# A change to a kernel

A Trainium2 kernel in raw Bass. Each change is traced through the code before it is run; then its result is given, and at the end why.

## The inputs

From the reference program:

~~~python
kernel_name = 'mk_macaron_d1_jaxref_r8_b32a26'
_drawn_inputs = setup_inputs
def setup_inputs(seed: int=0):
    np.random.seed(seed)
    _w = jnp.asarray
    def _L0_attn_setup():
        import jax, jax.numpy as jnp
        import numpy as np
        D_MODEL = 256
        N_HEADS = 16
        HEAD_DIM = D_MODEL // N_HEADS
        ROPE_THETA = 10000.0
        BATCH = 2
        SEQ_LEN = 256
        def _apply_rope(x):
            S = x.shape[2]
            inv_freq = 1.0 / ROPE_THETA ** (jnp.arange(0, HEAD_DIM, 2, dtype=jnp.float32) / HEAD_DIM)
            t = jnp.arange(S, dtype=jnp.float32)
            freqs = jnp.outer(t, inv_freq)
            cos = jnp.cos(freqs)
            sin = jnp.sin(freqs)
            x1 = x[..., 0::2]
            x2 = x[..., 1::2]
            rot = jnp.stack([x1 * cos - x2 * sin, x1 * sin + x2 * cos], axis=-1)
            return rot.reshape(x.shape)
        key = jax.random.key(seed)
        ks = jax.random.split(key, 5)
        scale = 1.0 / np.sqrt(D_MODEL)
        x = jax.random.normal(ks[0], (BATCH, SEQ_LEN, D_MODEL), dtype=jnp.float32)
        Wq = jax.random.normal(ks[1], (D_MODEL, D_MODEL), dtype=jnp.float32) * scale
        Wk = jax.random.normal(ks[2], (D_MODEL, D_MODEL), dtype=jnp.float32) * scale
        Wv = jax.random.normal(ks[3], (D_MODEL, D_MODEL), dtype=jnp.float32) * scale
        Wo = jax.random.normal(ks[4], (D_MODEL, D_MODEL), dtype=jnp.float32) * scale
        return {'x': x, 'Wq': Wq, 'Wk': Wk, 'Wv': Wv, 'Wo': Wo}
    _L0_attn_in = _L0_attn_setup()
    def _L0_ffn_setup():
        import jax, jax.numpy as jnp
        import numpy as np
        EPS = 1e-08
        def _bit_quant(w):
            scale = jnp.maximum(jnp.mean(jnp.abs(w)), EPS)
            w_ternary = jnp.clip(jnp.round(w / scale), -1.0, 1.0)
            return w + jax.lax.stop_gradient(w_ternary - w)
        key = jax.random.key(seed)
        k = jax.random.split(key, 5)
        emb, dff = (256, 1024)
        B, S = (4, 256)
        x = jax.random.normal(k[0], (B, S, emb), dtype=jnp.float32)
        w1 = jax.random.normal(k[1], (dff, emb), dtype=jnp.float32) * 0.02
        b1 = jax.random.normal(k[2], (dff,), dtype=jnp.float32) * 0.02
        w2 = jax.random.normal(k[3], (emb, dff), dtype=jnp.float32) * 0.02
        b2 = jax.random.normal(k[4], (emb,), dtype=jnp.float32) * 0.02
        return {'x': x, 'w1': w1, 'b1': b1, 'w2': w2, 'b2': b2}
    _L0_ffn_in = _L0_ffn_setup()
    _d = {'L0_attn_x': _L0_attn_in['x'], 'L0_attn_Wq': _L0_attn_in['Wq'], 'L0_attn_Wk': _L0_attn_in['Wk'], 'L0_attn_Wv': _L0_attn_in['Wv'], 'L0_attn_Wo': _L0_attn_in['Wo'], 'L0_ffn_w1': _L0_ffn_in['w1'], 'L0_ffn_b1': _L0_ffn_in['b1'], 'L0_ffn_w2': _L0_ffn_in['w2'], 'L0_ffn_b2': _L0_ffn_in['b2']}
    _x0 = _d['L0_attn_x']
    _d['L0_attn_x'] = jax.random.normal(jax.random.fold_in(jax.random.key(seed), 1), (16, 256, 256), dtype=_x0.dtype)
    del _x0
    return _d
def setup_inputs(seed=0):
    import zlib
    import numpy as np
    out = dict(_drawn_inputs(seed))
    spreads = {}
    factors = {'L0_attn_Wq': 8.0,
     'L0_attn_Wk': 8.0,
     'L0_attn_Wv': 8.0,
     'L0_attn_Wo': 8.0,
     'L0_ffn_b1': 8.0,
     'L0_ffn_b2': 200.0}
    for name, (base, spread) in spreads.items():
        noise = np.random.default_rng([zlib.crc32(name.encode()), seed]).standard_normal(out[name].shape)
        drawn = base * np.exp(spread * noise) if base else spread * noise
        out[name] = jnp.asarray(drawn.astype(out[name].dtype))
    for name, factor in factors.items():
        out[name] = (out[name] * factor).astype(out[name].dtype)
    return out
~~~

## The kernel

This version passes the check below. Parts that the changes do not touch are left out, as marked.

~~~python
import concourse.bass as bass
from concourse import mybir
from contextlib import ExitStack
import numpy as np
F32 = mybir.dt.float32
F32R = mybir.dt.float32r
BF16 = mybir.dt.bfloat16
ALU = mybir.AluOpType
ACT = mybir.ActivationFunctionType
AX = mybir.AxisListType
P = 128
BATCH, SEQ, D, F, HEADS = 16, 256, 256, 1024, 16
HD = D // HEADS
KC = D // P
FC = F // P
TILES = BATCH * SEQ // P
CT = 4
CHUNKS = TILES // CT
LAST = CHUNKS - 1
CN = CT * P
QT = SEQ // P
GROUPS = HEADS // 4
BY_ACT = (0, 2, 4)
BY_DVE = (1, 3, 5, 6, 7)
LN_EPS = 1e-5
QUANT_EPS = 1e-8
MASKED = -1e30
PARTS = 3
SPLIT = 6 * HD
ROWS = SPLIT + PARTS
def macaron_kernel(nc, x, w1t, b1, w2t, b2, wqk, wv, wo, rope_cos, rope_sin, out):
    ctx = ExitStack()
    with ctx:
        def sb(name, shape, dt=F32):
            return ctx.enter_context(nc.sbuf_tensor(name, shape, dt))
        def bank(name):
            return ctx.enter_context(nc.psum_tensor(name, [P, 512], F32))
        def sem(name):
            return ctx.enter_context(nc.semaphore(name))
        banks = [bank(f"bank{i}") for i in range(8)]
        scratch = nc.dram_tensor("qk_parts", (BATCH, PARTS, 4, HD, 8, SEQ), BF16, kind="Internal").ap()
        res = sb("res", [P, TILES, D])
        w1q = sb("w1q", [P, KC, F], F32R)
        w2q = sb("w2q", [P, FC, D], F32R)
        b1c = sb("b1c", [P, FC])
        b2h = sb("b2h", [P, D])
        wqk_hi, wqk_lo = sb("wqk_hi", [P, KC, 2 * D], F32R), sb("wqk_lo", [P, KC, 2 * D], F32R)
        wv_hi, wv_lo = sb("wv_hi", [P, KC, D], F32R), sb("wv_lo", [P, KC, D], F32R)
        wo_hi, wo_lo = sb("wo_hi", [P, KC, D], F32R), sb("wo_lo", [P, KC, D], F32R)
        cos_t = sb("cos_t", [P, QT, HD])
        sin_t = sb("sin_t", [P, QT, 2, HD // 2])
        ident = sb("ident", [P, P])
        ident_b = sb("ident_b", [P, P], BF16)
        mask_qk = sb("mask_qk", [P, 4, P], BF16)
# ... lines 55 to 72 left out
        bias_in, attw_in, x_in = sem("bias_in"), sem("attw_in"), sem("x_in")
# ... lines 74 to 83 left out
        def normaliser(pool, step, done, n, tiles):
            t = slice(0, tiles)
            mean_e, mean_o = stats[:, t, 1], stats[:, t, 4]
            pool.tensor_tensor(both[:, t, :], stats[:, t, 1:3], stats[:, t, 4:6], ALU.add).then_inc(step, 1)
            pool.tensor_tensor(apart[:, t], mean_e, mean_o, ALU.subtract).then_inc(step, 1)
            pool.wait_ge(step, 5 * n + 2)
            pool.tensor_tensor(apart[:, t], apart[:, t], apart[:, t], ALU.mult).then_inc(step, 1)
            pool.tensor_scalar(variance[:, t], both[:, t, 1], 4.0 / D, 4.0 * LN_EPS, ALU.mult, ALU.add).then_inc(step, 1)
            pool.tensor_scalar(mean[:, t], both[:, t, 0], 0.5, None, ALU.mult)
            pool.wait_ge(step, 5 * n + 4)
# ... lines 94 to 98 left out
        def moments(pool, n):
            pool.wait_ge(ln_stat, CT * n + CT)
            normaliser(pool, ln_mom, ln_rstd, n, CT)
        def ln_stats(c):
            for t in range(CT):
                nc.vector.bn_stats(stats[:, t, :], res[:, CT * c + t, :]).then_inc(ln_stat, 1)
        def ln_apply(dve, c, n):
            dve.wait_ge(ln_rstd, 2 * n + 2)
            for t in range(CT):
                nc.vector.tensor_scalar(xn[:, t, :], res[:, CT * c + t, :], mean[:, t:t + 1], rstd[:, t:t + 1],
                                        ALU.subtract, ALU.mult).then_inc(xn_ready, 1)
        def transpose_x(pe, n):
            pe.wait_ge(xn_ready, CT * n + CT)
            pe.wait_ge(xt_lo_s, KC * n)
            for k in range(KC):
                for t in range(CT):
                    last = nc.tensor.transpose(banks[k][:, t * P:(t + 1) * P], xn[:, t, k * P:(k + 1) * P], ident[:])
                last.then_inc(xt_ps, 1)
        def round_xt(act, n):
            for k in range(KC):
                act.wait_ge(xt_ps, KC * n + k + 1)
                nc.scalar.copy(xt_hi[:, k, :], banks[k][:]).then_inc(xt_hi_s, 1)
        def split_xt(dve, n):
            for k in range(KC):
# ... lines 123 to 139 left out
        def feed_forward(phase):
# ... lines 141 to 143 left out
            with nc.sbuf_tensor(f"g{phase}", [P, FC, CN], F32) as g, \
                    nc.sbuf_tensor(f"g_hi{phase}", [P, FC, CN], F32R) as g_hi, \
                    nc.sbuf_tensor(f"g_lo{phase}", [P, FC, CN], F32R) as g_lo, ExitStack() as staging:
                if phase == 0:
                    def st(name, shape):
                        return staging.enter_context(nc.sbuf_tensor(name, shape, F32))
# ... lines 150 to 155 left out
                def threshold(m):
                    nc.vector.wait_ge(s_mean, m + 1)
                    nc.vector.tensor_scalar(thr[:, m, 0:1], y_bank[m][:, 0:1], QUANT_EPS, 0.5, ALU.max, ALU.mult).then_inc(s_thr, 1)
                    nc.vector.wait_ge(s_thr, 2 * m + 1)
                    nc.vector.tensor_scalar(thr[:, m, 1:2], thr[:, m, 0:1], -1.0, None, ALU.mult).then_inc(s_thr, 1)
                @block.sync
                def _(sp):
                    if phase == 0:
                        def load_x(c):
                            sp.dma_start(res[:, bass.ts(c, CT), :], x[bass.ts(c, CN), :].rearrange("(t p) d -> p t d", p=P))\
                              .then_inc(x_in, 16)
                        load_x(0)
                        for k in range(2):
                            sp.dma_start(w1f[:, k, :], w1t[k * P:(k + 1) * P, :]).then_inc(w1_in[k], 16)
                        w2v = w2t.rearrange("(c p) f -> p c f", p=P)
                        for k in range(2):
                            sp.dma_start(w2f[:, 4 * k:4 * k + 4, :], w2v[:, 4 * k:4 * k + 4, :]).then_inc(w2_in, 16)
                        for _, _, full, src in att_weights:
                            sp.dma_start(full[:], src.rearrange("(c p) f -> p c f", p=P)).then_inc(attw_in, 16)
                        sp.dma_start(cos_t[:], rope_cos.rearrange("(c p) f -> p c f", p=P)).then_inc(attw_in, 16)
                        sp.dma_start(sin_t[:], rope_sin.rearrange("(c p) a f -> p c a f", p=P)).then_inc(attw_in, 16)
                        with sp.Fori(1, CHUNKS) as c:
                            sp.wait_ge(x_in, 16 * c)
                            load_x(c)
                        sp.wait_ge(attw_in, 80)
                    else:
                        with sp.Fori(0, CHUNKS) as c:
                            sp.wait_ge(y_done, CT * (base + c) + CT + 2)
                            sp.dma_start(out[bass.ts(c, CN), :].rearrange("(t p) d -> p t d", p=P), res[:, bass.ts(c, CT), :])\
                              .then_inc(out_s, 16)
                        sp.wait_ge(out_s, 16 * CHUNKS)
                @block.gpsimd
                def _(pool):
                    if phase == 0:
                        constants(pool)
                        moments(pool, 0)
                        pool.wait_ge(bias_in, 32)
                        pool.tensor_scalar(b2h[:], b2f[:], 0.5, None, ALU.mult).then_inc(b2_ready, 1)
                        pool.wait_ge(s_thr, 4)
                        for k in range(4):
                            pool.tensor_scalar(tern[1][:, k * 512:(k + 1) * 512], raw[1][:, k * 512:(k + 1) * 512],
                                               thr[:, 1, 1:2], None, ALU.is_lt).then_inc(s_low, 1)
                        pool.wait_ge(b2_ready, 1)
                    def residual(c):
                        pool.wait_ge(xn_ready, CT * (norm + c) + CT)
                        pool.tensor_tensor(res[:, bass.ts(c, CT), :], res[:, bass.ts(c, CT), :],
                                           b2h[:].unsqueeze(1).broadcast_to([P, CT, D]), ALU.add).then_inc(xb_ready, 1)
                    residual(0)
                    with pool.Fori(1, CHUNKS) as c:
                        moments(pool, c + norm)
                        residual(c)
                    if phase == 0:
                        moments(pool, CHUNKS)
                        for n, (hi, lo, full, _) in enumerate(att_weights):
                            pool.wait_ge(s_whi, n + 1)
                            pool.tensor_tensor(lo[:], full[:], hi[:].bitcast(F32), ALU.subtract).then_inc(s_wlo, 1)
                        pool.wait_ge(s_wlo, len(att_weights))
                @block.vector
                def _(dve):
                    if phase == 0:
# ... lines 216 to 222 left out
                        dve.wait_ge(s_fold, 2)
                        nc.vector.tensor_reduce(wtot[:, 0:1], wsum[:], AX.X, ALU.add).then_inc(s_tot, 1)
                        ln_apply(dve, 0, 0)
                        threshold(0)
                        for half in range(2):
                            f = slice(half * F // 2, (half + 1) * F // 2)
                            if half == 0:
                                dve.wait_ge(s_thr, 2)
                            nc.vector.tensor_scalar(w1q[:, :, f], w1f[:, :, f], thr[:, 0, 1:2], None, ALU.is_lt).then_inc(s_low1, 1)
                            dve.wait_ge(s_low1, half + 1)
                            nc.vector.scalar_tensor_tensor(w1q[:, :, f], w1f[:, :, f], thr[:, 0, 0:1], w1q[:, :, f].bitcast(F32),
                                                           ALU.is_gt, ALU.subtract).then_inc(s_quant, 1)
                            if half == 0:
                                split_xt(dve, 0)
                                dve.wait_ge(s_fold2, 4)
                                nc.vector.tensor_reduce(wtot[:, 1:2], wsum2[:], AX.X, ALU.add).then_inc(s_tot, 1)
                        threshold(1)
                    def low_part(gc, f):
                        if f in BY_ACT:
                            dve.wait_ge(ghi_act, len(BY_ACT) * gc + BY_ACT.index(f) + 1)
                        else:
                            dve.wait_ge(ghi_s, len(BY_DVE) * gc + BY_DVE.index(f) + 1)
                        nc.vector.tensor_tensor(g_lo[:, f, :], g[:, f, :], g_hi[:, f, :].bitcast(F32), ALU.subtract)\
                          .then_inc(glo_s, 1)
# ... lines 247 to 252 left out
                    def chunk(c, following):
# ... lines 254 to 259 left out
                        for f in range(FC):
                            if f in BY_DVE:
                                dve.wait_ge(g_ready, 4 + FC * gc + f + 1)
                                nc.vector.tensor_copy(g_hi[:, f, :], g[:, f, :]).then_inc(ghi_s, 1)
                            if f > 0:
                                if first and f % 2 == 1:
# ... lines 266 to 284 left out
                def _(act):
                    act.preload_act_table(ACT.Gelu)
                    if phase == 0:
                        act.sem_inc(g_ready, 4)
                        with nc.allow_non_contiguous_dma(reason="b1 is 4 KiB in all"):
                            act.dma_start(b1c[:], b1.rearrange("(c p) -> p c", p=P)).then_inc(bias_in, 16)
                        act.dma_start(b2f[:], b2.partition_broadcast(P)).then_inc(bias_in, 16)
                    def chunk(c, more):
                        gc = c + base
                        for f in range(FC):
                            act.wait_ge(h_ready, FC * gc + f + 1)
                            nc.scalar.activation(g[:, f, :], h_bank[f % 4][:], ACT.Gelu, bias=b1c[:, f:f + 1]).then_inc(g_ready, 1)
                            if f - 1 in BY_ACT:
                                act.wait_ge(g_ready, 4 + FC * gc + f)
                                nc.scalar.copy(g_hi[:, f - 1, :], g[:, f - 1, :]).then_inc(ghi_act, 1)
                        if more:
                            round_xt(act, c + norm + 1)
                    if phase == 0:
                        act.wait_ge(w2_in, 32)
                        for k in range(4):
                            nc.scalar.activation(g[:, k, :], raw[1][:, k * 512:(k + 1) * 512], ACT.Abs,
                                                 accum_out=wsum2[:, k:k + 1]).then_inc(s_fold2, 1)
                        round_xt(act, 0)
                        act.wait_ge(attw_in, 80)
                        for hi, _, full, _ in att_weights:
                            nc.scalar.copy(hi[:], full[:]).then_inc(s_whi, 1)
                        act.wait_ge(bias_in, 32)
                        act.wait_ge(s_fold2, 4)
                    with act.Fori(0, LAST) as c:
                        chunk(c, True)
                    chunk(LAST, phase == 0)
# ... lines 316 to 360 left out
        with nc.sbuf_tensor("v_all", [P, TILES, D], F32) as v_all, ExitStack() as heads:
            q6, k6 = ([heads.enter_context(nc.sbuf_tensor(f"{n}6_{p}", [ROWS, HEADS, SEQ], BF16)) for p in range(2)] for n in "qk")
            v_pad = [heads.enter_context(nc.sbuf_tensor(f"v_pad{p}", [P, QT, HEADS, 32], F32)) for p in range(2)]
# ... lines 364 to 369 left out
Q_RUNS = ((0, 0, 2), (2, 0, 3), (5, 0, 1))
K_RUNS = ((0, 0, 3), (3, 0, 1), (4, 0, 2))
LOADS = 16 * (len(Q_RUNS) + len(K_RUNS))
def load_heads(sp, scratch, q6, k6, loaded, at, par, half):
    heads = slice(8 * half, 8 * half + 8)
    for buf, qk, runs in ((q6, 0, Q_RUNS), (k6, 1, K_RUNS)):
        for slot, part, n in runs:
            sp.dma_start(buf[par][slot * HD:(slot + n) * HD, heads, :].rearrange("r h s -> r (h s)"),
                         scratch[at, part:part + n, 2 * qk + half].rearrange("a d h s -> (a d) (h s)")
                         if n == 1 else scratch[at, part:part + n, 2 * qk + half].rearrange("a d h s -> a d (h s)"))\
              .then_inc(loaded[par][half], 16)
def project(nc, sem, banks, scratch, res, v_all, wqk_hi, wqk_lo, wv_hi, wv_lo, cos_t, sin_t, ident, ident_b,
            stats, normaliser, mean, rstd, xn, xt_hi, xt_lo, q6, k6, v_pad, loaded, pad_cols, ones_rows):
    (stat_s, mom_s, rstd_s, xn_s, xt_ps, hi_s, lo_s, qk_ready, v_ready, rope_s, rot_s, top_s,
     rest_s, mid_s, low_s, parts_ps, parts_sb, stored, v_done, ones_in) = (sem("qkv_" + n) for n in (
        "stat", "mom", "rstd", "xn", "xt_ps", "hi", "lo", "qk_ready", "v_ready", "rope", "rot", "top",
        "rest", "mid", "low", "parts_ps", "parts_sb", "stored", "v_done", "ones_in"))
    xt_bank, qk_bank, v_bank, part_bank = banks[0], banks[1:3], banks[3:5], banks[5:8]
    PAIRS = BATCH // 2
    def steady(eng, body):
        for b in range(2):
            body(b, b, 0)
        with eng.Fori(1, PAIRS - 2) as i:
            for k in range(2):
                body(2 * i + k, k, i)
        for b in range(BATCH - 4, BATCH):
            body(b, b % 2, b // 2)
    def known(b, least, most):
        return not isinstance(b, int) or least <= b <= most
    with nc.sbuf_tensor("by_cos", [P, QT, 2 * D], F32) as by_cos, nc.sbuf_tensor("by_sin", [P, QT, 2 * D], F32) as by_sin, \
            nc.sbuf_tensor("rot", [P, QT, 2 * D], F32) as rot, nc.sbuf_tensor("rest", [P, QT, 2 * D], F32) as rest, \
            nc.sbuf_tensor("parts", [P, QT, PARTS, 2 * D], BF16) as parts, \
            nc.sbuf_tensor("parts_t", [P, PARTS, 4, SEQ], BF16) as parts_t, nc.Block() as block:
        xt = [(xt_hi[:, :, k * SEQ:(k + 1) * SEQ], xt_lo[:, :, k * SEQ:(k + 1) * SEQ]) for k in range(2)]
        xt_view = xt_bank[:].rearrange("p (k n) -> p k n", k=KC)
        @block.vector
        def _(dve):
            def statistics(pair):
                for t in range(CT):
                    nc.vector.bn_stats(stats[:, t, :], res[:, CT * pair + t, :]).then_inc(stat_s, 1)
            def normalise(pair):
                dve.wait_ge(rstd_s, 2 * pair)
                for t in range(CT):
                    nc.vector.tensor_scalar(xn[:, t, :], res[:, CT * pair + t, :], mean[:, t:t + 1], rstd[:, t:t + 1],
                                            ALU.subtract, ALU.mult).then_inc(xn_s, 1)
            def low_xt(b, par):
                dve.wait_ge(hi_s, b - 1)
                nc.vector.tensor_tensor(xt[par][1], xt_view, xt[par][0].bitcast(F32), ALU.subtract).then_inc(lo_s, 1)
            def take_rest(b):
                for t in range(QT):
                    dve.wait_ge(top_s, QT * b + t + 1)
                    nc.vector.tensor_tensor(rest[:, t, :], rot[:, t, :], parts[:, t, 0, :], ALU.subtract).then_inc(rest_s, 1)
            def rotate(b):
                for t in range(QT):
                    dve.wait_ge(qk_ready, QT * b + t + 1)
                    nc.vector.tensor_tensor(by_cos[:, t, :].rearrange("p (a d h) -> p a d h", a=4, h=8),
                                            qk_bank[t][:].rearrange("p (a d h) -> p a d h", a=4, h=8),
                                            cos_t[:, t, :].unsqueeze(1).unsqueeze(3).broadcast_to([P, 4, HD, 8]), ALU.mult)
                    q = qk_bank[t][:].rearrange("p (a d e h) -> p a d e h", a=4, e=2, h=8)
                    s = by_sin[:, t, :].rearrange("p (a d e h) -> p a d e h", a=4, e=2, h=8)
                    for e in range(2):
                        last = nc.vector.tensor_tensor(s[:, :, :, e, :], q[:, :, :, 1 - e, :],
                                                       sin_t[:, t, e, :].unsqueeze(1).unsqueeze(3).broadcast_to([P, 4, HD // 2, 8]),
                                                       ALU.mult)
                    last.then_inc(rope_s, 1)
            def body(b, par, pair):
                if known(b, 1, BATCH):
                    take_rest(b - 1)
                if known(b, 1, BATCH - 2):
                    low_xt(b + 1, 1 - par)
                rotate(b)
                if par == 0 and known(b, 0, BATCH - 4):
                    normalise(pair + 1)
                if par == 1 and known(b, 0, BATCH - 5):
                    statistics(pair + 2)
            statistics(1)
            steady(dve, body)
            take_rest(BATCH - 1)
        @block.gpsimd
        def _(pool):
            def moments(pair):
                pool.wait_ge(stat_s, CT * pair)
                normaliser(pool, mom_s, rstd_s, pair - 1, CT)
            def low(b):
                for t in range(QT):
                    pool.wait_ge(mid_s, QT * b + t + 1)
                    pool.tensor_tensor(parts[:, t, 2, :], rest[:, t, :], parts[:, t, 1, :], ALU.subtract).then_inc(low_s, 1)
            def body(b, par, pair):
                if known(b, 1, BATCH):
                    low(b - 1)
                for t in range(QT):
                    pool.wait_ge(rope_s, QT * b + t + 1)
                    pool.tensor_tensor(rot[:, t, :], by_cos[:, t, :], by_sin[:, t, :], ALU.add).then_inc(rot_s, 1)
                if par == 1 and known(b, 0, BATCH - 5):
                    moments(pair + 2)
            moments(1)
            steady(pool, body)
            low(BATCH - 1)
        @block.scalar
        def _(act):
            def round_xt(b, par):
                act.wait_ge(xt_ps, b - 1)
                nc.scalar.copy(xt[par][0], xt_view).then_inc(hi_s, 1)
            def middle(b):
                for t in range(QT):
                    act.wait_ge(rest_s, QT * b + t + 1)
                    nc.scalar.copy(parts[:, t, 1, :], rest[:, t, :]).then_inc(mid_s, 1)
            def evacuate(b):
                act.wait_ge(stored, 16 * b)
                for j in range(PARTS):
                    act.wait_ge(parts_ps, PARTS * b + j + 1)
                    nc.scalar.copy(parts_t[:, j, :, :].rearrange("p a s -> p (a s)"), part_bank[j][:].bitcast(BF16))\
                      .then_inc(parts_sb, 1)
            def body(b, par, pair):
                if known(b, 1, BATCH - 2):
                    round_xt(b + 1, 1 - par)
                if known(b, 1, BATCH):
                    middle(b - 1)
                for t in range(QT):
                    act.wait_ge(v_ready, QT * b + t + 1)
                    nc.scalar.copy(v_all[:, QT * b + t, :], v_bank[t][:, 0:D]).then_inc(v_done, 1)
                if known(b, 1, BATCH):
                    evacuate(b - 1)
                for t in range(QT):
                    act.wait_ge(rot_s, QT * b + t + 1)
                    nc.scalar.copy(parts[:, t, 0, :], rot[:, t, :]).then_inc(top_s, 1)
            for p in range(2):
                nc.scalar.copy(v_pad[p][:, :, :, HD:2 * HD],
                               pad_cols[:].unsqueeze(1).unsqueeze(1).broadcast_to([P, QT, HEADS, HD]))
            steady(act, body)
            middle(BATCH - 1)
            evacuate(BATCH - 1)
        @block.tensor
        def _(pe):
            def transpose_x(b, par):
                pe.wait_ge(xn_s, 2 * (b - par))
                if known(b, 3, BATCH):
                    pe.wait_ge(lo_s, b - 2)
                for k in range(KC):
                    for t in range(QT):
                        last = nc.tensor.transpose(xt_bank[:, k * SEQ + t * P:k * SEQ + (t + 1) * P],
                                                   xn[:, QT * par + t, k * P:(k + 1) * P], ident[:])
                last.then_inc(xt_ps, 1)
            def transpose_parts(b):
                for j in range(PARTS):
                    pe.wait_ge((top_s, mid_s, low_s)[j], QT * b + QT)
                    if known(b, 1, BATCH):
                        pe.wait_ge(parts_sb, PARTS * (b - 1) + j + 1)
                    view = part_bank[j][:].bitcast(BF16).rearrange("p (a s) -> p a s", a=4)
                    for t in range(QT):
                        for a in range(4):
                            last = nc.tensor.transpose(view[:, a, t * P:(t + 1) * P], parts[:, t, j, a * P:(a + 1) * P], ident_b[:])
                    last.then_inc(parts_ps, 1)
            passes = [(k, a, w) for a, w in ((0, 0), (0, 1), (1, 0)) for k in range(KC)]
            def body(b, par, pair):
                if known(b, 2, BATCH - 2):
                    transpose_x(b + 1, 1 - par)
                if known(b, 2, BATCH):
                    pe.wait_ge(hi_s, b - 1)
                    pe.wait_ge(lo_s, b - 1)
                for t in range(QT):
                    for o, w_hi, w_lo, ready, used in ((qk_bank[t][:], wqk_hi, wqk_lo, qk_ready, rope_s),
                                                       (v_bank[t][:, 0:D], wv_hi, wv_lo, v_ready, v_done)):
                        if known(b, 1, BATCH):
                            pe.wait_ge(used, QT * b - QT + t + 1)
                        for n, (k, a, w) in enumerate(passes):
                            last = nc.tensor.matmul(o, xt[par][a][:, k, t * P:(t + 1) * P], (w_hi, w_lo)[w][:, k, :],
                                                    start=n == 0, stop=n == len(passes) - 1)
                        last.then_inc(ready, 1)
                if isinstance(b, int) and b == 1:
                    transpose_x(2, 0)
                if known(b, 1, BATCH):
                    transpose_parts(b - 1)
            steady(pe, body)
            transpose_parts(BATCH - 1)
        @block.sync
        def _(sp):
            def store(b):
                sp.wait_ge(parts_sb, PARTS * b + PARTS)
                sp.dma_start(scratch[b].rearrange("j a d h s -> (d h) (j a) s"),
                             parts_t[:].rearrange("p j a s -> p (j a) s")).then_inc(stored, 16)
            for p in range(2):
                sp.dma_start(k6[p][SPLIT:ROWS, :, :], ones_rows[:].unsqueeze(1).broadcast_to([PARTS, HEADS, SEQ])).then_inc(ones_in, 16)
            sp.wait_ge(ones_in, 32)
            store(0)
            store(1)
            sp.wait_ge(stored, 32)
            for n in range(4):
                load_heads(sp, scratch, q6, k6, loaded, n // 2, n // 2, n % 2)
                store(2 + n)
            with sp.Fori(6, BATCH) as b:
                store(b)
            sp.wait_ge(stored, 16 * BATCH)
def attend(nc, sem, banks, scratch, res, v_all, wo_hi, wo_lo, ident, ident_b, mask_qk, mask_kq, q6, k6, v_pad, loaded,
           following, moments, ln_stats, ln_apply, transpose_x, round_xt, split_xt):
    U = 3 * GROUPS
    HALF = HEADS // 2
# ... lines 567 to 572 left out
    with ExitStack() as ctx:
        def sb(name, shape, dt=F32):
            return ctx.enter_context(nc.sbuf_tensor(name, shape, dt))
# ... lines 576 to 585 left out
        block = ctx.enter_context(nc.Block())
# ... lines 587 to 635 left out
        def nothing(*_):
            pass
        @block.sync
        def _(sp):
            def T(b, g, u):
                if u == 2 and g % 2 == 1 and b.refill:
                    sp.wait_ge(t_ready, U * b.at + 3 * g + 3)
                    load_heads(sp, scratch, q6, k6, loaded, b.at + 2, b.par, g // 2)
            def MT(b, half):
                sp.wait_ge(mt_sb, 2 * b.at + half + 1)
                for j in range(PARTS):
                    sp.dma_start(q6[b.par][SPLIT + j:SPLIT + j + 1, HALF * half:HALF * half + HALF, :],
                                 mt[half][j * HALF:(j + 1) * HALF, :]).then_inc(m_loaded[b.par][half], 16)
            schedule(nothing, T, nothing, MT, nothing, nothing, nothing, nothing, nothing, sp.Fori)
        @block.gpsimd
        def _(pool):
            def pad(b):
                pool.tensor_copy(v_pad[b.par][:, :, :, 0:HD],
                                 v_all[:, bass.ts(b.at, QT), :].rearrange("p t (h e) -> p t h e", e=HD)).then_inc(vp_ready, 1)
            def MAX(b, half):
                n = 5 * (2 * b.at + half)
                pool.wait_ge(s_done, U * b.at + 6 * half + 6)
                pool.tensor_tensor(neg[:], zero[:], mx[:, half, :, :], ALU.subtract).then_inc(max_s, 1)
                if b.second or half:
                    pool.wait_ge(mt_ps, 2 * b.at + half)
                pool.tensor_tensor(m_parts[:, :, 0, :], zero[:], mx[:, half, :, :], ALU.subtract).then_inc(max_s, 1)
                pool.wait_ge(max_s, n + 2)
                pool.tensor_tensor(neg_rest[:], neg[:], m_parts[:, :, 0, :], ALU.subtract).then_inc(max_s, 1)
                pool.wait_ge(max_s, n + 3)
                pool.tensor_tensor(m_parts[:, :, 1, :], neg_rest[:], zero[:], ALU.add).then_inc(max_s, 1)
                pool.wait_ge(max_s, n + 4)
                pool.tensor_tensor(m_parts[:, :, 2, :], neg_rest[:], m_parts[:, :, 1, :], ALU.subtract).then_inc(max_s, 1)
            def PV(b, g):
                if g == GROUPS - 1 and b.refill:
                    pool.wait_ge(pv_done, GROUPS * b.at + GROUPS)
                    pad(b + 2)
            def NEXT(g):
                if g == 0:
                    moments(pool, following)
            pool.memset(m_parts[:], 0.0).then_inc(zeroed, 1)
            pool.wait_ge(zeroed, 1)
            pool.memset(zero[:], 0.0).then_inc(zeroed, 1)
            pool.wait_ge(zeroed, 2)
            for p in range(2):
                pad(Batch(p, p))
            schedule(nothing, nothing, MAX, nothing, PV, nothing, nothing, nothing, NEXT, pool.Fori)
# ... lines 682 to 724 left out
        def _(act):
            def T(b, g, u):
                if u == 0 and (b.second or g >= 2):
                    act.wait_ge(pv_done, GROUPS * b.at + g - 1)
                act.wait_ge(t_ready, U * b.at + 3 * g + u + 1)
                nc.scalar.activation(probs[g % 2][:, 512 * u:512 * u + 512], t_ring[(3 * g + u) % 2][:], ACT.Exp, scale=0.25)\
                  .then_inc(t_done, 1)
            def PV(b, g):
                act.wait_ge(pv_done, GROUPS * b.at + g + 1)
                if b.second or g >= 2:
                    act.wait_ge(turned, GROUPS * b.at + g - 1)
                nc.scalar.copy(o_sb[g % 2][:], o_bank[g % 2][:, 0:SEQ]).then_inc(o_copied, 1)
            def MT(b, half):
                act.wait_ge(mt_ps, 2 * b.at + half + 1)
                if b.second:
                    act.wait_ge(m_loaded[1 - b.par][half], 48 * b.before)
                nc.scalar.copy(mt[half][:], turn_bank[0:PARTS * HALF, 0:SEQ // 2].bitcast(BF16)).then_inc(mt_sb, 1)
            def ANT(b):
                act.wait_ge(att_ps, b.at + 1)
                nc.scalar.copy(att_hi[:].rearrange("p k s -> p (k s)"), out_bank[:]).then_inc(att_hi_s, 1)
            def NEXT(g):
                if g == 3:
                    round_xt(act, following)
            act.preload_act_table(ACT.Exp)
            schedule(nothing, T, nothing, MT, PV, nothing, ANT, nothing, NEXT, act.Fori)
        @block.tensor
        def _(pe):
# ... lines 752 to 811 left out
            def OT(b, g):
# ... lines 813 to 821 left out
                last.then_inc(turned, 1)
            def MT(b, half):
                pe.wait_ge(max_s, 10 * b.at + 5 * half + 5)
                if b.second:
                    pe.wait_ge(normed, GROUPS * (b.at - 1) + 2 * half)
                elif half:
                    pe.wait_ge(mt_sb, 1)
# ... lines 829 to 854 left out
class Batch:
    def __init__(self, at, par):
        self.at, self.par = at, par
    def __add__(self, n):
        return Batch(self.at + n, (self.par + n) % 2)
    def __sub__(self, n):
        return Batch(self.at - n, (self.par - n) % 2)
    @property
    def known(self):
        return isinstance(self.at, int)
    @property
# ... lines 866 to 871 left out
    last = property(lambda self: self.known and self.at == BATCH - 1)
# ... lines 873 to 875 left out
def kernel(**inputs):
# ... lines 877 to 880 left out
    angle = np.outer(np.arange(SEQ, dtype=np.float32), freq).astype(np.float32)
    cos, sin = np.cos(angle), np.sin(angle)
    def by_row(w):
        return np.asarray(w).T.reshape(D, 2, 8, HD).transpose(0, 1, 3, 2).reshape(D, D)
    arrays = {
        "x": inputs["L0_attn_x"].reshape(BATCH * SEQ, D),
        "w1t": inputs["L0_ffn_w1"].T,
# ... lines 888 to 890 left out
        "wqk": np.concatenate([by_row(inputs["L0_attn_Wq"]), by_row(inputs["L0_attn_Wk"])], axis=1),
        "wv": inputs["L0_attn_Wv"].T,
        "wo": inputs["L0_attn_Wo"].T,
        "rope_cos": np.repeat(cos, 2, axis=1),
        "rope_sin": np.stack([-sin, sin], axis=1),
    }
    arrays = {n: np.ascontiguousarray(a) for n, a in arrays.items()}
    args = [nc.dram_tensor(n, a.shape, mybir.dt.from_np(a.dtype), kind="ExternalInput").ap() for n, a in arrays.items()]
    out = nc.dram_tensor("out", (BATCH * SEQ, D), F32, kind="ExternalOutput").ap()
# ... lines 900 to 903 left out
~~~

## The check

Each version is built for the chip and then run in the instruction-level simulator with its race detector on. The run must end, and the outputs must be finite and agree with the reference within bounds. A version can fail by a data race, a semaphore race, a deadlock, NaN or inf, wrong values, a read of memory that it has not written, or a refusal by the build. The simulator fills memory that was never written with NaN and refuses most reads of bytes that still belong to an earlier tile. The race detector takes semaphore waits and drains, with what follows from them, as order. Queue order serves between TensorE's matmuls and transposes, except in the row-tile case below; on another engine it does not order a compute instruction's write after an earlier compute instruction's read, whatever the distance. It also counts as data races, when nothing orders them, two engines on one PSUM bank and 32-partition quadrant, reads included; two matmuls from different row tiles of one tiling mode into one bank and quadrant; and two Pool instructions in which different Q7 cores both read or both write the same 16 partitions, the cores being counted from each operand's start partition. A wait on an engine's compute instruction covers its earlier compute instructions. Most reads of SBUF or PSUM bytes last written under another tensor's name are refused, padding included.

## Change 1, to the kernel above

~~~diff
--- before.py
+++ after.py
@@ -38,7 +38,7 @@
         def sem(name):
             return ctx.enter_context(nc.semaphore(name))
         banks = [bank(f"bank{i}") for i in range(8)]
-        scratch = nc.dram_tensor("qk_parts", (BATCH, PARTS, 4, HD, 8, SEQ), BF16, kind="Internal").ap()
+        scratch = nc.dram_tensor("qk_parts", (BATCH, PARTS, 2, 2, HD // 2, HEADS, SEQ), BF16, kind="Internal").ap()
         res = sb("res", [P, TILES, D])
         w1q = sb("w1q", [P, KC, F], F32R)
         w2q = sb("w2q", [P, FC, D], F32R)
@@ -47,8 +47,8 @@
         wqk_hi, wqk_lo = sb("wqk_hi", [P, KC, 2 * D], F32R), sb("wqk_lo", [P, KC, 2 * D], F32R)
         wv_hi, wv_lo = sb("wv_hi", [P, KC, D], F32R), sb("wv_lo", [P, KC, D], F32R)
         wo_hi, wo_lo = sb("wo_hi", [P, KC, D], F32R), sb("wo_lo", [P, KC, D], F32R)
-        cos_t = sb("cos_t", [P, QT, HD])
-        sin_t = sb("sin_t", [P, QT, 2, HD // 2])
+        cos_t = sb("cos_t", [P, SEQ])
+        sin_t = sb("sin_t", [P, 2, SEQ])
         ident = sb("ident", [P, P])
         ident_b = sb("ident_b", [P, P], BF16)
         mask_qk = sb("mask_qk", [P, 4, P], BF16)
@@ -172,8 +172,8 @@
                             sp.dma_start(w2f[:, 4 * k:4 * k + 4, :], w2v[:, 4 * k:4 * k + 4, :]).then_inc(w2_in, 16)
                         for _, _, full, src in att_weights:
                             sp.dma_start(full[:], src.rearrange("(c p) f -> p c f", p=P)).then_inc(attw_in, 16)
-                        sp.dma_start(cos_t[:], rope_cos.rearrange("(c p) f -> p c f", p=P)).then_inc(attw_in, 16)
-                        sp.dma_start(sin_t[:], rope_sin.rearrange("(c p) a f -> p c a f", p=P)).then_inc(attw_in, 16)
+                        sp.dma_start(cos_t[:], rope_cos).then_inc(attw_in, 16)
+                        sp.dma_start(sin_t[:], rope_sin).then_inc(attw_in, 16)
                         with sp.Fori(1, CHUNKS) as c:
                             sp.wait_ge(x_in, 16 * c)
                             load_x(c)
@@ -375,16 +375,16 @@
     for buf, qk, runs in ((q6, 0, Q_RUNS), (k6, 1, K_RUNS)):
         for slot, part, n in runs:
             sp.dma_start(buf[par][slot * HD:(slot + n) * HD, heads, :].rearrange("r h s -> r (h s)"),
-                         scratch[at, part:part + n, 2 * qk + half].rearrange("a d h s -> (a d) (h s)")
-                         if n == 1 else scratch[at, part:part + n, 2 * qk + half].rearrange("a d h s -> a d (h s)"))\
+                         scratch[at, part:part + n, qk, :, :, heads, :].rearrange("a e d h s -> (a e d) (h s)")
+                         if n == 1 else scratch[at, part:part + n, qk, :, :, heads, :].rearrange("a e d h s -> a (e d) (h s)"))\
               .then_inc(loaded[par][half], 16)
 def project(nc, sem, banks, scratch, res, v_all, wqk_hi, wqk_lo, wv_hi, wv_lo, cos_t, sin_t, ident, ident_b,
             stats, normaliser, mean, rstd, xn, xt_hi, xt_lo, q6, k6, v_pad, loaded, pad_cols, ones_rows):
     (stat_s, mom_s, rstd_s, xn_s, xt_ps, hi_s, lo_s, qk_ready, v_ready, rope_s, rot_s, top_s,
-     rest_s, mid_s, low_s, parts_ps, parts_sb, stored, v_done, ones_in) = (sem("qkv_" + n) for n in (
+     rest_s, mid_s, low_s, stored, v_done, ones_in) = (sem("qkv_" + n) for n in (
         "stat", "mom", "rstd", "xn", "xt_ps", "hi", "lo", "qk_ready", "v_ready", "rope", "rot", "top",
-        "rest", "mid", "low", "parts_ps", "parts_sb", "stored", "v_done", "ones_in"))
-    xt_bank, qk_bank, v_bank, part_bank = banks[0], banks[1:3], banks[3:5], banks[5:8]
+        "rest", "mid", "low", "stored", "v_done", "ones_in"))
+    xt_bank, qk_bank, v_bank = banks[0], (banks[1:3], banks[3:5]), banks[5:7]
     PAIRS = BATCH // 2
     def steady(eng, body):
         for b in range(2):
@@ -396,10 +396,12 @@
             body(b, b % 2, b // 2)
     def known(b, least, most):
         return not isinstance(b, int) or least <= b <= most
-    with nc.sbuf_tensor("by_cos", [P, QT, 2 * D], F32) as by_cos, nc.sbuf_tensor("by_sin", [P, QT, 2 * D], F32) as by_sin, \
-            nc.sbuf_tensor("rot", [P, QT, 2 * D], F32) as rot, nc.sbuf_tensor("rest", [P, QT, 2 * D], F32) as rest, \
-            nc.sbuf_tensor("parts", [P, QT, PARTS, 2 * D], BF16) as parts, \
-            nc.sbuf_tensor("parts_t", [P, PARTS, 4, SEQ], BF16) as parts_t, nc.Block() as block:
+    def four(name, dt=F32):
+        return nc.sbuf_tensor(name, [P, 2, 2 * SEQ], dt)
+    with four("by_cos") as by_cos, four("by_sin") as by_sin, four("rot") as rot, four("rest") as rest, \
+            nc.sbuf_tensor("parts0", [P, PARTS, 2, 2 * SEQ], BF16) as parts0, \
+            nc.sbuf_tensor("parts1", [P, PARTS, 2, 2 * SEQ], BF16) as parts1, nc.Block() as block:
+        parts = parts0, parts1
         xt = [(xt_hi[:, :, k * SEQ:(k + 1) * SEQ], xt_lo[:, :, k * SEQ:(k + 1) * SEQ]) for k in range(2)]
         xt_view = xt_bank[:].rearrange("p (k n) -> p k n", k=KC)
         @block.vector
@@ -415,90 +417,78 @@
             def low_xt(b, par):
                 dve.wait_ge(hi_s, b - 1)
                 nc.vector.tensor_tensor(xt[par][1], xt_view, xt[par][0].bitcast(F32), ALU.subtract).then_inc(lo_s, 1)
-            def take_rest(b):
-                for t in range(QT):
-                    dve.wait_ge(top_s, QT * b + t + 1)
-                    nc.vector.tensor_tensor(rest[:, t, :], rot[:, t, :], parts[:, t, 0, :], ALU.subtract).then_inc(rest_s, 1)
-            def rotate(b):
-                for t in range(QT):
-                    dve.wait_ge(qk_ready, QT * b + t + 1)
-                    nc.vector.tensor_tensor(by_cos[:, t, :].rearrange("p (a d h) -> p a d h", a=4, h=8),
-                                            qk_bank[t][:].rearrange("p (a d h) -> p a d h", a=4, h=8),
-                                            cos_t[:, t, :].unsqueeze(1).unsqueeze(3).broadcast_to([P, 4, HD, 8]), ALU.mult)
-                    q = qk_bank[t][:].rearrange("p (a d e h) -> p a d e h", a=4, e=2, h=8)
-                    s = by_sin[:, t, :].rearrange("p (a d e h) -> p a d e h", a=4, e=2, h=8)
+            def take_rest(b, par):
+                for t in range(2):
+                    dve.wait_ge(top_s, 2 * b + t + 1)
+                    nc.vector.tensor_tensor(rest[:, t, :], rot[:, t, :], parts[par][:, 0, t, :], ALU.subtract).then_inc(rest_s, 1)
+            def rotate(b, par):
+                for t in range(2):
+                    dve.wait_ge(qk_ready, 2 * b + t + 1)
+                    q = qk_bank[par][t][:].rearrange("p (e s) -> p e s", e=2)
+                    nc.vector.tensor_tensor(by_cos[:, t, :].rearrange("p (e s) -> p e s", e=2), q,
+                                            cos_t[:].unsqueeze(1).broadcast_to([P, 2, SEQ]), ALU.mult)
                     for e in range(2):
-                        last = nc.vector.tensor_tensor(s[:, :, :, e, :], q[:, :, :, 1 - e, :],
-                                                       sin_t[:, t, e, :].unsqueeze(1).unsqueeze(3).broadcast_to([P, 4, HD // 2, 8]),
-                                                       ALU.mult)
+                        last = nc.vector.tensor_tensor(by_sin[:, t, e * SEQ:(e + 1) * SEQ], q[:, 1 - e, :], sin_t[:, e, :], ALU.mult)
                     last.then_inc(rope_s, 1)
             def body(b, par, pair):
                 if known(b, 1, BATCH):
-                    take_rest(b - 1)
+                    take_rest(b - 1, 1 - par)
                 if known(b, 1, BATCH - 2):
                     low_xt(b + 1, 1 - par)
-                rotate(b)
+                rotate(b, par)
                 if par == 0 and known(b, 0, BATCH - 4):
                     normalise(pair + 1)
                 if par == 1 and known(b, 0, BATCH - 5):
                     statistics(pair + 2)
             statistics(1)
             steady(dve, body)
-            take_rest(BATCH - 1)
+            take_rest(BATCH - 1, 1)
         @block.gpsimd
         def _(pool):
             def moments(pair):
                 pool.wait_ge(stat_s, CT * pair)
                 normaliser(pool, mom_s, rstd_s, pair - 1, CT)
-            def low(b):
-                for t in range(QT):
-                    pool.wait_ge(mid_s, QT * b + t + 1)
-                    pool.tensor_tensor(parts[:, t, 2, :], rest[:, t, :], parts[:, t, 1, :], ALU.subtract).then_inc(low_s, 1)
+            def low(b, par):
+                for t in range(2):
+                    pool.wait_ge(mid_s, 2 * b + t + 1)
+                    pool.tensor_tensor(parts[par][:, 2, t, :], rest[:, t, :], parts[par][:, 1, t, :], ALU.subtract).then_inc(low_s, 1)
             def body(b, par, pair):
                 if known(b, 1, BATCH):
-                    low(b - 1)
-                for t in range(QT):
-                    pool.wait_ge(rope_s, QT * b + t + 1)
+                    low(b - 1, 1 - par)
+                for t in range(2):
+                    pool.wait_ge(rope_s, 2 * b + t + 1)
                     pool.tensor_tensor(rot[:, t, :], by_cos[:, t, :], by_sin[:, t, :], ALU.add).then_inc(rot_s, 1)
                 if par == 1 and known(b, 0, BATCH - 5):
                     moments(pair + 2)
             moments(1)
             steady(pool, body)
-            low(BATCH - 1)
+            low(BATCH - 1, 1)
         @block.scalar
         def _(act):
             def round_xt(b, par):
                 act.wait_ge(xt_ps, b - 1)
                 nc.scalar.copy(xt[par][0], xt_view).then_inc(hi_s, 1)
-            def middle(b):
-                for t in range(QT):
-                    act.wait_ge(rest_s, QT * b + t + 1)
-                    nc.scalar.copy(parts[:, t, 1, :], rest[:, t, :]).then_inc(mid_s, 1)
-            def evacuate(b):
-                act.wait_ge(stored, 16 * b)
-                for j in range(PARTS):
-                    act.wait_ge(parts_ps, PARTS * b + j + 1)
-                    nc.scalar.copy(parts_t[:, j, :, :].rearrange("p a s -> p (a s)"), part_bank[j][:].bitcast(BF16))\
-                      .then_inc(parts_sb, 1)
+            def middle(b, par):
+                for t in range(2):
+                    act.wait_ge(rest_s, 2 * b + t + 1)
+                    nc.scalar.copy(parts[par][:, 1, t, :], rest[:, t, :]).then_inc(mid_s, 1)
             def body(b, par, pair):
                 if known(b, 1, BATCH - 2):
                     round_xt(b + 1, 1 - par)
                 if known(b, 1, BATCH):
-                    middle(b - 1)
-                for t in range(QT):
-                    act.wait_ge(v_ready, QT * b + t + 1)
-                    nc.scalar.copy(v_all[:, QT * b + t, :], v_bank[t][:, 0:D]).then_inc(v_done, 1)
-                if known(b, 1, BATCH):
-                    evacuate(b - 1)
-                for t in range(QT):
-                    act.wait_ge(rot_s, QT * b + t + 1)
-                    nc.scalar.copy(parts[:, t, 0, :], rot[:, t, :]).then_inc(top_s, 1)
+                    middle(b - 1, 1 - par)
+                act.wait_ge(v_ready, b + 1)
+                nc.scalar.copy(v_all[:, bass.ts(b, QT), :].rearrange("p t d -> p (t d)"), v_bank[par][:]).then_inc(v_done, 1)
+                if known(b, 2, BATCH):
+                    act.wait_ge(stored, 16 * (b - 1))
+                for t in range(2):
+                    act.wait_ge(rot_s, 2 * b + t + 1)
+                    nc.scalar.copy(parts[par][:, 0, t, :], rot[:, t, :]).then_inc(top_s, 1)
             for p in range(2):
                 nc.scalar.copy(v_pad[p][:, :, :, HD:2 * HD],
                                pad_cols[:].unsqueeze(1).unsqueeze(1).broadcast_to([P, QT, HEADS, HD]))
             steady(act, body)
-            middle(BATCH - 1)
-            evacuate(BATCH - 1)
+            middle(BATCH - 1, 1)
         @block.tensor
         def _(pe):
             def transpose_x(b, par):
@@ -510,16 +500,6 @@
                         last = nc.tensor.transpose(xt_bank[:, k * SEQ + t * P:k * SEQ + (t + 1) * P],
                                                    xn[:, QT * par + t, k * P:(k + 1) * P], ident[:])
                 last.then_inc(xt_ps, 1)
-            def transpose_parts(b):
-                for j in range(PARTS):
-                    pe.wait_ge((top_s, mid_s, low_s)[j], QT * b + QT)
-                    if known(b, 1, BATCH):
-                        pe.wait_ge(parts_sb, PARTS * (b - 1) + j + 1)
-                    view = part_bank[j][:].bitcast(BF16).rearrange("p (a s) -> p a s", a=4)
-                    for t in range(QT):
-                        for a in range(4):
-                            last = nc.tensor.transpose(view[:, a, t * P:(t + 1) * P], parts[:, t, j, a * P:(a + 1) * P], ident_b[:])
-                    last.then_inc(parts_ps, 1)
             passes = [(k, a, w) for a, w in ((0, 0), (0, 1), (1, 0)) for k in range(KC)]
             def body(b, par, pair):
                 if known(b, 2, BATCH - 2):
@@ -527,38 +507,43 @@
                 if known(b, 2, BATCH):
                     pe.wait_ge(hi_s, b - 1)
                     pe.wait_ge(lo_s, b - 1)
+                for t in range(2):
+                    if known(b, 2, BATCH):
+                        pe.wait_ge(rope_s, 2 * (b - 2) + t + 1)
+                    for e in range(2):
+                        for n, (k, a, w) in enumerate(passes):
+                            last = nc.tensor.matmul(qk_bank[par][t][:, e * SEQ:(e + 1) * SEQ],
+                                                    (wqk_hi, wqk_lo)[w][:, k, (2 * t + e) * P:(2 * t + e + 1) * P],
+                                                    xt[par][a][:, k, :], start=n == 0, stop=n == len(passes) - 1)
+                    last.then_inc(qk_ready, 1)
+                if known(b, 2, BATCH):
+                    pe.wait_ge(v_done, b - 1)
                 for t in range(QT):
-                    for o, w_hi, w_lo, ready, used in ((qk_bank[t][:], wqk_hi, wqk_lo, qk_ready, rope_s),
-                                                       (v_bank[t][:, 0:D], wv_hi, wv_lo, v_ready, v_done)):
-                        if known(b, 1, BATCH):
-                            pe.wait_ge(used, QT * b - QT + t + 1)
-                        for n, (k, a, w) in enumerate(passes):
-                            last = nc.tensor.matmul(o, xt[par][a][:, k, t * P:(t + 1) * P], (w_hi, w_lo)[w][:, k, :],
-                                                    start=n == 0, stop=n == len(passes) - 1)
-                        last.then_inc(ready, 1)
+                    for n, (k, a, w) in enumerate(passes):
+                        last = nc.tensor.matmul(v_bank[par][:, t * D:(t + 1) * D], xt[par][a][:, k, t * P:(t + 1) * P],
+                                                (wv_hi, wv_lo)[w][:, k, :], start=n == 0, stop=n == len(passes) - 1)
+                last.then_inc(v_ready, 1)
                 if isinstance(b, int) and b == 1:
                     transpose_x(2, 0)
-                if known(b, 1, BATCH):
-                    transpose_parts(b - 1)
             steady(pe, body)
-            transpose_parts(BATCH - 1)
         @block.sync
         def _(sp):
-            def store(b):
-                sp.wait_ge(parts_sb, PARTS * b + PARTS)
-                sp.dma_start(scratch[b].rearrange("j a d h s -> (d h) (j a) s"),
-                             parts_t[:].rearrange("p j a s -> p (j a) s")).then_inc(stored, 16)
+            def store(b, par):
+                sp.wait_ge(low_s, 2 * b + 2)
+                sp.dma_start(scratch[b].rearrange("j q e d h s -> (d h) (j q e) s"),
+                             parts[par][:].rearrange("p j q (e s) -> p (j q e) s", e=2)).then_inc(stored, 16)
             for p in range(2):
                 sp.dma_start(k6[p][SPLIT:ROWS, :, :], ones_rows[:].unsqueeze(1).broadcast_to([PARTS, HEADS, SEQ])).then_inc(ones_in, 16)
             sp.wait_ge(ones_in, 32)
-            store(0)
-            store(1)
+            store(0, 0)
+            store(1, 1)
             sp.wait_ge(stored, 32)
             for n in range(4):
                 load_heads(sp, scratch, q6, k6, loaded, n // 2, n // 2, n % 2)
-                store(2 + n)
-            with sp.Fori(6, BATCH) as b:
-                store(b)
+                store(2 + n, n % 2)
+            with sp.Fori(3, PAIRS) as i:
+                for k in range(2):
+                    store(2 * i + k, k)
             sp.wait_ge(stored, 16 * BATCH)
 def attend(nc, sem, banks, scratch, res, v_all, wo_hi, wo_lo, ident, ident_b, mask_qk, mask_kq, q6, k6, v_pad, loaded,
            following, moments, ln_stats, ln_apply, transpose_x, round_xt, split_xt):
@@ -881,7 +866,7 @@
     angle = np.outer(np.arange(SEQ, dtype=np.float32), freq).astype(np.float32)
     cos, sin = np.cos(angle), np.sin(angle)
     def by_row(w):
-        return np.asarray(w).T.reshape(D, 2, 8, HD).transpose(0, 1, 3, 2).reshape(D, D)
+        return np.asarray(w).T.reshape(D, HEADS, HD // 2, 2).transpose(0, 3, 2, 1).reshape(D, D)
     arrays = {
         "x": inputs["L0_attn_x"].reshape(BATCH * SEQ, D),
         "w1t": inputs["L0_ffn_w1"].T,
@@ -891,8 +876,8 @@
         "wqk": np.concatenate([by_row(inputs["L0_attn_Wq"]), by_row(inputs["L0_attn_Wk"])], axis=1),
         "wv": inputs["L0_attn_Wv"].T,
         "wo": inputs["L0_attn_Wo"].T,
-        "rope_cos": np.repeat(cos, 2, axis=1),
-        "rope_sin": np.stack([-sin, sin], axis=1),
+        "rope_cos": np.repeat(cos.T, HEADS, axis=0),
+        "rope_sin": np.repeat(np.stack([-sin.T, sin.T], axis=1), HEADS, axis=0),
     }
     arrays = {n: np.ascontiguousarray(a) for n, a in arrays.items()}
     args = [nc.dram_tensor(n, a.shape, mybir.dt.from_np(a.dtype), kind="ExternalInput").ap() for n, a in arrays.items()]
~~~

### Trace

1. The diff, hunk by hunk.
- `scratch` becomes (16, 3, 2, 2, 8, 16, 256) BF16.
- `cos_t` becomes [P, 256] and `sin_t` [P, 2, 256]; their loads lose the rearranges.
- `load_heads` indexes `scratch[at, part:part + n, qk, :, :, heads, :]`.
- `project` drops `parts_ps` and `parts_sb`. Banks: xt 0, qk (1,2) and (3,4), v 5 and 6.
- `by_cos`, `by_sin`, `rot`, `rest` are [P, 2, 512]; `parts0` and `parts1` replace `parts` and `parts_t`.
- DVE, Pool and ACT bodies take a parity. `evacuate` goes, and ACT waits on `stored` at 16*(b-1).
- PE computes q and k already transposed, with one v bank per batch; `transpose_parts` goes.
- SP `store(b, par)` waits on `low_s` and reads `parts[par]`; its loop is now in pairs from 3.
- Host `by_row`, `rope_cos` and `rope_sin` are reordered.

2. Layout. `by_row` gives columns (e, d, h), so columns (2t+e)*128 + d*16 + h are q (t=0) or k (t=1). With the weight slice stationary, the output partition is d*16+h. `np.repeat(cos.T, HEADS, axis=0)` is (128, 256) with row d*16+h; the sine is (128, 2, 256) in the same rows. For e=0, `by_sin` is q[1]*(-sin); for e=1 it is q[0]*sin. Both match the reference rotation. The head dimension is now ordered (e, d) for q and k alike, so dot products are unchanged.

3. Scratch strides are s 1, h 256, d 4096, e 32768, q 65536, j 131072. In `store`, (d h) merges to 128 rows at stride 256 and (j q e) to 12 at stride 32768. The source is [128, 12, 256], the same shape. In `load_heads`, (e d) merges to 16 at stride 4096 and (h s) to a 2048-element run. For n=1 the outer dimension has size 1, and for n>1 it stays separate. Bounds hold: `heads` ends at 16.

4. PSUM. Does the `start` for e=1 damage e=0 in one bank? It clears written-bits over the bank, but e=0 has already had all six passes, and the Trainium skill's PSUM page says only bits are cleared, not data. The v halves work likewise. Nothing later accumulates on the first half, so this closes.

5. PE reuse. At b=2, t=0 PE waits `rope_s` >= 1, the increment on the last `by_sin` op of b=0, t=0, covering the `by_cos` read too. At b=9, t=1 it waits 16, the end of b=7. For v, `v_done` >= b-1 at b=2 is 1, the ACT copy of b=0; at b=15 it is 14, the copy of b=13. Banks are free when rewritten.

6. `xt` reuse. ACT rounds batch 3 into `xt[1]` after `xt_ps` >= 2. `transpose_x(3,1)` is issued in PE body 2, after the matmuls of b=1 that read `xt[1]`. Closed. `normalise(2)` follows `rotate(2)`, whose `qk_ready` 6 is later on PE than `transpose_x(3)`, so `xn` is no longer read.

7. `by_cos` and `by_sin`: `rotate(b)` follows `take_rest(b - 1, 1 - par)`, which waits both tops of b-1. ACT made those after `rot_s`, so Pool's reads are over. `rot`: Pool's add of b follows `low(b-1)`, whose `mid_s` waits imply ACT's top copies and DVE's rests of b-1 are done. `rest`: writing b-1 waits `top_s`, after Pool's add of b-1, which follows `low(b-2)`. All three close.

8. `parts[par]` is written by ACT (index 0), ACT (1) and Pool (2), and read by the store DMA two batches earlier. The intended guard is `act.wait_ge(stored, 16 * (b - 1))`. At b=2 it is 16, meant as store(0); at b=4 it is 48, stores 0 to 2. Middle and low follow that wait through `rest_s` and `mid_s`, so all three slots rely on it.

9. Can another store's increments meet that wait? `store(b, par)` waits only `low_s` >= 2b+2. At b=2, ACT runs `middle(1)` before the `stored` wait. That gives `mid_s` 4, Pool's `low(1)` gives `low_s` 4, and SP issues `store(1, 1)`. Between `store(0, 0)` and `store(1, 1)` SP has no wait on `stored`. Does an indirect chain order them? `low_s` 4 comes from `mid_s` 3 and 4, from `rest_s`, from `top_s` 3 and 4 of ACT body 1, where `known(b, 2, BATCH)` is false and there is no `stored` wait. None exists.

10. So store(0) and store(1) can be in flight together, both adding to `stored`, while ACT waits for 16. The Trainium skill's DMA page says two in-flight DMAs sharing a semaphore can let such a wait pass before the first has landed, and that completion on one queue is not FIFO. Eight parts of each make 16 while `parts0` is still being read.

11. Does it recur? At b=3 the wait is 32 and SP's own `sp.wait_ge(stored, 32)` holds store(2) back, so that one is sound. At b=4 the wait is 48: `middle(3)` precedes it, so `low_s` 8 can release store(3) with store(2) unfinished; only `load_heads` is issued between. The middle trip b=8 waits 112, with store(7) releasable beside store(6). The last, b=15, waits 224, with store(14) beside store(13). Before the change `evacuate(b)` waited 16*b before the copies that released store(b), so one store was in flight at a time. The double buffer removed that.

12. Deadlock. PE body 2 needs `xn_s` 4 (DVE body 0) and `lo_s` 1 (DVE body 1, after ACT's round on `xt_ps` 1 from the end of PE body 1). ACT body 2's `middle(1)` needs `take_rest(1)`, first in DVE body 2. `stored` 16 needs `low_s` 2 from Pool body 1. PE body 3 needs `xn_s` 8 from DVE body 2, which needs nothing of PE past body 2. No cycle. SP stores 0, 1, 2 to 5, then 6 to 15: sixteen, matching `16 * BATCH`.

13. Other operands: `xt[par][a][:, k, :]` is a [128, 256] moving operand and the weight slice is [128, 128]. The v copy is 512 wide on both sides. The eighteen semaphore names match the eighteen targets. The persistent tables grow by 2816 bytes; attention's buffers are partly left out, so no total can be formed.

14. Weighing. Arithmetic, banks and progress hold. The fault is ACT's wait on `stored` at 16*(b-1), first at b=2, which increments of store(0) and store(1) can both meet because nothing orders one before the other. The missing order holds on every schedule. The overwrite of `parts0` under a running store is its consequence, so a semaphore race is the likelier first report, with a data race next. If same-queue DMA completions were counted as ordered, the version would pass.

Verdict before the run: it fails with a semaphore race (chance of passing: 23 in 100).

### Result

The version failed with a semaphore race.

~~~text
SemaphoreRace: SP (I-2032) increments semaphore 153:qkv_stored from 16 to 32 and is not ordered after Activation (I-1546)'s wait for it >= 16, which can be met by SP (I-2030) (incremented it to 16) and also by this update: on hardware the wait may pass after either.
~~~

## Trying a fix

Steps 9 and 10 found this: SP's I-2030 is `store(0, 0)`, I-2032 is `store(1, 1)`, and Activation's I-1546 is body 2's wait for 16 on `qkv_stored`. Each parity needs its own count, so that both stores may still overlap; step 11's later waits need it too.

~~~diff
--- before.py
+++ after.py
@@ -382,7 +382,8 @@
             stats, normaliser, mean, rstd, xn, xt_hi, xt_lo, q6, k6, v_pad, loaded, pad_cols, ones_rows):
     (stat_s, mom_s, rstd_s, xn_s, xt_ps, hi_s, lo_s, qk_ready, v_ready, rope_s, rot_s, top_s,
-     rest_s, mid_s, low_s, stored, v_done, ones_in) = (sem("qkv_" + n) for n in (
+     rest_s, mid_s, low_s, stored0, stored1, v_done, ones_in) = (sem("qkv_" + n) for n in (
         "stat", "mom", "rstd", "xn", "xt_ps", "hi", "lo", "qk_ready", "v_ready", "rope", "rot", "top",
-        "rest", "mid", "low", "stored", "v_done", "ones_in"))
+        "rest", "mid", "low", "stored0", "stored1", "v_done", "ones_in"))
+    stored = stored0, stored1
     xt_bank, qk_bank, v_bank = banks[0], (banks[1:3], banks[3:5]), banks[5:7]
     PAIRS = BATCH // 2
@@ -481,5 +482,5 @@
                 nc.scalar.copy(v_all[:, bass.ts(b, QT), :].rearrange("p t d -> p (t d)"), v_bank[par][:]).then_inc(v_done, 1)
                 if known(b, 2, BATCH):
-                    act.wait_ge(stored, 16 * (b - 1))
+                    act.wait_ge(stored[par], 16 * pair)
                 for t in range(2):
                     act.wait_ge(rot_s, 2 * b + t + 1)
@@ -532,5 +533,5 @@
                 sp.wait_ge(low_s, 2 * b + 2)
                 sp.dma_start(scratch[b].rearrange("j q e d h s -> (d h) (j q e) s"),
-                             parts[par][:].rearrange("p j q (e s) -> p (j q e) s", e=2)).then_inc(stored, 16)
+                             parts[par][:].rearrange("p j q (e s) -> p (j q e) s", e=2)).then_inc(stored[par], 16)
             for p in range(2):
                 sp.dma_start(k6[p][SPLIT:ROWS, :, :], ones_rows[:].unsqueeze(1).broadcast_to([PARTS, HEADS, SEQ])).then_inc(ones_in, 16)
@@ -538,5 +539,6 @@
             store(0, 0)
             store(1, 1)
-            sp.wait_ge(stored, 32)
+            for p in range(2):
+                sp.wait_ge(stored[p], 16)
             for n in range(4):
                 load_heads(sp, scratch, q6, k6, loaded, n // 2, n // 2, n % 2)
@@ -545,5 +547,6 @@
                 for k in range(2):
                     store(2 * i + k, k)
-            sp.wait_ge(stored, 16 * BATCH)
+            for p in range(2):
+                sp.wait_ge(stored[p], 16 * PAIRS)
 def attend(nc, sem, banks, scratch, res, v_all, wo_hi, wo_lo, ident, ident_b, mask_qk, mask_kq, q6, k6, v_pad, loaded,
            following, moments, ln_stats, ln_apply, transpose_x, round_xt, split_xt):
~~~

Body b waits for `16 * pair` on its own parity, which is every store of that parity through b-2. `store(b, par)` follows that wait through `top_s`, `rest_s`, `mid_s` and `low_s`, so its increments are ordered after it. SP ends at 128 on each semaphore, eight stores apiece. There are 19 semaphores here against 20 before the change. The remaining risk is a fault in rotation layout or attention that the early stop hid. Chance of passing: 88 in 100.

The patched version passed the check.

The pass confirms that a count per parity clears the reported race, and that the check finds no second fault in the changed layout, banks or waits; the patched version was not run on a chip. The patch cures the fault. Two stores may still overlap, and ACT and SP wait for the same stores as before. It gives up one semaphore and nothing of the change. The printed lines show no other wait on `stored` left to mend.

## Why change 1 failed

The deciding rule is in the message and in the Trainium skill's DMA page: while two DMAs are in flight on one semaphore, a wait for a count that leaves out the later DMA can be met before the earlier has landed.

Before the change, `act.wait_ge(stored, 16 * b)` in `evacuate` came ahead of the copies that released store b, so one store was in flight.

A chip can be harmed too, since ACT could overwrite `parts0` while its store still reads it (not run).

The trace in hindsight. The verdict before the run was right. Steps 8 to 11 decided it, and they hold. Recounted, `rope_s` 16 at b=9, the waits 48, 112 and 224 in step 11, eighteen semaphores and 2816 bytes all hold. The result settles step 14's doubt: completions of two stores from the same SP queue are not taken as ordered. The patched version's pass supports the closed steps on layout, banks, buffer reuse and progress, which it leaves unchanged. The overwrite of `parts0` that step 14 ranks next is a consequence of this fault and is gone in the patched version.

To carry over. When a buffer is doubled and its guard is loosened from the latest DMA to the one before, check whether the two DMAs now in flight share a completion semaphore. A count that leaves out the later DMA cannot tell which of them finished. Give each buffer its own semaphore, or issue the later DMA only after that wait or after the earlier DMA has landed, which gives up their overlap.
